# A change to a kernel

A Trainium2 kernel in Tile for eight cores. Each change is traced through the code before it is run; then its result is given, and at the end why.

## The reference

~~~python
import numpy as np
import jax
import jax.numpy as jnp
def _softmax(x, axis=-1):
    return jax.nn.softmax(x, axis=axis)
def _gelu(x):
    return jax.nn.gelu(x, approximate=True)
def _silu(x):
    return jax.nn.silu(x)
def _sigmoid(x):
    return jax.nn.sigmoid(x)
def _layernorm(x, axis=-1, eps=1e-05):
    m = jnp.mean(x, axis=axis, keepdims=True)
    v = jnp.var(x, axis=axis, keepdims=True)
    return (x - m) / jnp.sqrt(v + eps)
def _scatter_add(tgt, idx, src, axis=0):
    return tgt.at[idx].add(src)
def _segment_sum(src, seg, n):
    return jax.ops.segment_sum(src, seg, n)
kernel_name = 'mk_prb_d1_jaxref_r8_0e9f28'
def setup_float32(seed: int=0):
    np.random.seed(seed)
    _w = jnp.asarray
    def _L0_attn_setup():
        import jax, jax.numpy as jnp
        import numpy as np
        N_EMBD = 128
        N_HEAD = 16
        HEAD_DIM = N_EMBD // N_HEAD
        LATENT_DIM = N_EMBD // 2
        B, T = (4, 256)
        key = jax.random.key(0)
        ks = jax.random.split(key, 5)
        def init(k, fan_in, fan_out):
            bound = 1.0 / np.sqrt(fan_in)
            return jax.random.uniform(k, (fan_in, fan_out), jnp.float32, -bound, bound)
        return {'x': jax.random.normal(ks[0], (B, T, N_EMBD), jnp.float32), 'Wc_down': init(ks[1], N_EMBD, LATENT_DIM), 'Wq_up': init(ks[2], LATENT_DIM, N_EMBD), 'Wkv_up': init(ks[3], LATENT_DIM, 2 * HEAD_DIM), 'Wc_proj': init(ks[4], N_EMBD, N_EMBD)}
    _L0_attn_in = _L0_attn_setup()
    def _L0_ffn_setup():
        import jax, jax.numpy as jnp
        import numpy as np
        B, S, D = (2, 256, 128)
        E, K, DFF = (8, 2, 4 * 128)
        EPS_GATE = 1e-08
        EPS_LN = 1e-05
        key = jax.random.key(0)
        ks = jax.random.split(key, 4)
        scaled = lambda k, shape, fan: jax.random.normal(k, shape, jnp.float32) / np.sqrt(fan).astype(np.float32)
        return {'x': jax.random.normal(ks[0], (B, S, D), jnp.float32), 'Wg': scaled(ks[1], (D, E), D), 'bg': jnp.zeros((E,), jnp.float32), 'W1': scaled(ks[2], (E, D, DFF), D), 'b1': jnp.zeros((E, DFF), jnp.float32), 'W2': scaled(ks[3], (E, DFF, D), DFF), 'b2': jnp.zeros((E, D), jnp.float32), 'gamma': jnp.ones((D,), jnp.float32), 'beta': jnp.zeros((D,), jnp.float32)}
    _L0_ffn_in = _L0_ffn_setup()
    _d = {'L0_attn_x': _L0_attn_in['x'], 'L0_attn_Wc_down': _L0_attn_in['Wc_down'], 'L0_attn_Wq_up': _L0_attn_in['Wq_up'], 'L0_attn_Wkv_up': _L0_attn_in['Wkv_up'], 'L0_attn_Wc_proj': _L0_attn_in['Wc_proj'], 'L0_ffn_Wg': _L0_ffn_in['Wg'], 'L0_ffn_bg': _L0_ffn_in['bg'], 'L0_ffn_W1': _L0_ffn_in['W1'], 'L0_ffn_b1': _L0_ffn_in['b1'], 'L0_ffn_W2': _L0_ffn_in['W2'], 'L0_ffn_b2': _L0_ffn_in['b2'], 'L0_ffn_gamma': _L0_ffn_in['gamma'], 'L0_ffn_beta': _L0_ffn_in['beta']}
    _x0 = _d['L0_attn_x']
    _d['L0_attn_x'] = jax.random.normal(jax.random.fold_in(jax.random.key(0), 1), (16, 512, 128), dtype=_x0.dtype)
    del _x0
    return _d
def reference_float32(L0_attn_x, L0_attn_Wc_down, L0_attn_Wq_up, L0_attn_Wkv_up, L0_attn_Wc_proj, L0_ffn_Wg, L0_ffn_bg, L0_ffn_W1, L0_ffn_b1, L0_ffn_W2, L0_ffn_b2, L0_ffn_gamma, L0_ffn_beta):
    def _L0_attn_ref(x, Wc_down, Wq_up, Wkv_up, Wc_proj):
        import jax, jax.numpy as jnp
        import numpy as np
        N_EMBD = 128
        N_HEAD = 16
        HEAD_DIM = N_EMBD // N_HEAD
        LATENT_DIM = N_EMBD // 2
        B, T = (4, 256)
        Bsz, Tlen, C = x.shape
        latent = x @ Wc_down
        q = (latent @ Wq_up).reshape(Bsz, Tlen, N_HEAD, HEAD_DIM)
        kv = latent @ Wkv_up
        k, v = (kv[..., :HEAD_DIM], kv[..., HEAD_DIM:])
        scale = 1.0 / np.sqrt(HEAD_DIM)
        att = jnp.einsum('bthd,bsd->bhts', q, k) * scale
        causal = jnp.tril(jnp.ones((Tlen, Tlen), dtype=bool))
        att = jnp.where(causal[None, None], att, -jnp.inf)
        att = jax.nn.softmax(att, axis=-1)
        y = jnp.einsum('bhts,bsd->bthd', att, v).reshape(Bsz, Tlen, C)
        return y @ Wc_proj
    def _L0_ffn_ref(x, Wg, bg, W1, b1, W2, b2, gamma, beta):
        import jax, jax.numpy as jnp
        import numpy as np
        B, S, D = (2, 256, 128)
        E, K, DFF = (8, 2, 4 * 128)
        EPS_GATE = 1e-08
        EPS_LN = 1e-05
        b, s, d = x.shape
        xf = x.reshape(-1, d)
        T = xf.shape[0]
        num_experts = Wg.shape[1]
        logits = xf @ Wg + bg
        w = jax.nn.softmax(logits, axis=-1)
        top_w, top_idx = jax.lax.top_k(w, K)
        top_w = top_w / (top_w.sum(axis=-1, keepdims=True) + EPS_GATE)
        cw = jnp.zeros((T, num_experts), xf.dtype).at[jnp.arange(T)[:, None], top_idx].add(top_w)
        out = jnp.zeros_like(xf)
        for e in range(num_experts):
            h = jax.nn.gelu(xf @ W1[e] + b1[e], approximate=False)
            y = h @ W2[e] + b2[e]
            out = out + cw[:, e:e + 1] * y
        mu = out.mean(axis=-1, keepdims=True)
        var = out.var(axis=-1, keepdims=True)
        out = (out - mu) / jnp.sqrt(var + EPS_LN) * gamma + beta
        return out.reshape(b, s, d)
    x = L0_attn_x
    xn = _layernorm(x, axis=-1)
    x = x + _L0_attn_ref(xn, L0_attn_Wc_down, L0_attn_Wq_up, L0_attn_Wkv_up, L0_attn_Wc_proj) + _L0_ffn_ref(xn, L0_ffn_Wg, L0_ffn_bg, L0_ffn_W1, L0_ffn_b1, L0_ffn_W2, L0_ffn_b2, L0_ffn_gamma, L0_ffn_beta)
    return x
_drawn_inputs = setup_float32
def setup_float32(seed=0):
    import zlib
    import numpy as np
    out = dict(_drawn_inputs(seed))
    spreads = {'L0_ffn_bg': (0.0, 0.435),
     'L0_ffn_b1': (0.0, 0.8),
     'L0_ffn_b2': (0.0, 0.605),
     'L0_ffn_gamma': (1.0, 0.6),
     'L0_ffn_beta': (0.0, 0.8)}
    factors = {'L0_attn_Wc_down': 3.915,
     'L0_attn_Wq_up': 8.0,
     'L0_attn_Wkv_up': 3.992,
     'L0_attn_Wc_proj': 3.981}
    for name, (base, spread) in spreads.items():
        noise = np.random.default_rng([zlib.crc32(name.encode()), seed]).standard_normal(out[name].shape)
        drawn = base * np.exp(spread * noise) if base else spread * noise
        out[name] = jnp.asarray(drawn.astype(out[name].dtype))
    for name, factor in factors.items():
        out[name] = (out[name] * factor).astype(out[name].dtype)
    return out
def setup_inputs():
    return {k: jnp.asarray(v).astype(jnp.bfloat16) for k, v in setup_float32(0).items()}
def reference(**inputs):
    out = reference_float32(**{k: v.astype(jnp.float32) for k, v in inputs.items()})
    return jax.tree.map(lambda v: v.astype(jnp.bfloat16), out)
~~~

## The kernel

This version passes the check below. Lines that stand in the diff are not repeated here, as marked.

~~~python
import numpy as np
import ml_dtypes
import concourse.bass as bass
import concourse.tile as tile
from concourse import mybir
F32 = mybir.dt.float32
BF = mybir.dt.bfloat16
F16 = mybir.dt.float16
ACTF = mybir.ActivationFunctionType
ALU = mybir.AluOpType
AX = mybir.AxisListType
NB = 2
NT = 4
NTB = NB * NT
# ... lines 15 to 68 stand in the diff
        nc.sync.dma_start(out=bgb[:], in_=ins["L0_ffn_bg"].rearrange("(o e) -> o e", o=1).broadcast_to([128, 8]))
        w1 = wp.tile([128, NE, 512], BF, name="w1")
        nc.sync.dma_start(out=w1[:], in_=ins["L0_ffn_W1"].rearrange("e c f -> c e f"))
        w2 = wp.tile([128, NE, 4, 128], BF, name="w2")
        nc.scalar.dma_start(out=w2[:], in_=ins["L0_ffn_W2"].rearrange("e (k p) c -> p e k c", p=128))
        b1r = wp.tile([32, 128], BF, name="b1r")
        nc.sync.dma_start(out=b1r[:], in_=ins["L0_ffn_b1"].rearrange("e (k p) -> (e k) p", p=128))
        b2 = wp.tile([8, 128], BF, name="b2")
        nc.sync.dma_start(out=b2[:], in_=ins["L0_ffn_b2"][:, :])
        wpj = wp.tile([128, 128], BF, name="wpj")
        nc.sync.dma_start(out=wpj[:], in_=ins["L0_attn_Wc_proj"][:, :])
        gam = wp.tile([128, 128], BF, name="gam")
# ... lines 81 to 87 stand in the diff
        wkrep = wp.tile([64, 16, 8], BF, name="wkrep")
        nc.gpsimd.tensor_copy(out=wkrep[:], in_=wkv[:, None, 0:8].broadcast_to([64, 16, 8]))
        def rstd_of(var_ap, n, tag):
# ... lines 91 to 97 stand in the diff
        for b in range(NB):
            st = kp.tile([128, 4, 6], F32, tag="st")
            mv = kp.tile([128, 4, 2], F32, tag="mv")
            for i in range(4):
                nc.vector.bn_stats(out=st[:, i, :], in_=x_sb[:, 4 * b + i, :])
            for i in range(4):
                nc.vector.bn_aggr(out=mv[:, i, :], in_=st[:, i, :])
            rs = rstd_of(mv[:, :, 1], 4, "x")
# ... lines 106 to 137 stand in the diff
        lg = ap.tile([128, NTB, 8], F32, name="lg")
        nc.vector.tensor_tensor(out=lg[:], in0=gp[:], in1=bgb[:, None, :].broadcast_to([128, NTB, 8]), op=ALU.add)
        mx8 = ap.tile([128, NTB, 8], F32, name="mx8")
        ix8 = ap.tile([128, NTB, 8], mybir.dt.uint32, name="ix8")
        for t in range(NTB):
            nc.vector.max_with_indices(out_max=mx8[:, t, :], out_indices=ix8[:, t, :], in_=lg[:, t, :])
        ixf = ap.tile([128, NTB, 2], F32, name="ixf")
        nc.vector.tensor_copy(out=ixf[:], in_=ix8[:, :, 0:2])
        pe8 = ap.tile([128, NTB, 8], F32, name="pe8")
        nc.vector.tensor_tensor(out=pe8[:], in0=mx8[:], in1=mx8[:, :, 0:1].broadcast_to([128, NTB, 8]), op=ALU.subtract)
        nc.scalar.activation(out=pe8[:], in_=pe8[:], func=ACTF.Exp)
        sm = ap.tile([128, NTB], F32, name="sm")
        nc.vector.tensor_reduce(out=sm[:], in_=pe8[:], axis=AX.X, op=ALU.add)
        rsm = ap.tile([128, NTB], F32, name="rsm")
        nc.vector.reciprocal(out=rsm[:], in_=sm[:])
        w12 = ap.tile([128, NTB, 2], F32, name="w12")
        nc.vector.tensor_tensor(out=w12[:], in0=pe8[:, :, 0:2], in1=rsm[:, :, None].broadcast_to([128, NTB, 2]), op=ALU.mult)
        den = ap.tile([128, NTB], F32, name="den")
        nc.vector.tensor_reduce(out=den[:], in_=w12[:], axis=AX.X, op=ALU.add)
        nc.vector.tensor_scalar(out=den[:], in0=den[:], scalar1=1e-8, scalar2=None, op0=ALU.add)
        nc.vector.reciprocal(out=den[:], in_=den[:])
# ... lines 159 to 165 stand in the diff
        nc.vector.tensor_tensor(out=oh[:], in0=oh[:], in1=w12[:, :, 1:2].broadcast_to([128, NTB, 8]), op=ALU.mult)
# ... lines 167 to 288 stand in the diff
            cc.remote_dma_broadcast_einops(every[:], osb[:].rearrange("p a b -> p (a b)"), remote_sem=recv, repeat="R p f -> S p R f")
            cc.wait_inc(recv, 16, acquire=[every[:]])
        nc.sync.dma_start(out=out.rearrange("(r b) (i p) c -> p r (b i) c", r=8, p=128),
                          in_=every[:].rearrange("p r (g c) -> p r g c", g=NTB))
~~~

## The check

Each version is built for the chip and then run in the instruction-level simulator with its race detector on. The run must end, and the outputs must be finite and agree with the reference within bounds. A version can fail by a data race, a semaphore race, a deadlock, NaN or inf, wrong values, a read of memory that it has not written, or a refusal by the build. The simulator fills memory that was never written with NaN and refuses most reads of bytes that still belong to an earlier tile. Tile gives a tile its slot at its first write; tiles of one tag take their slots in the order in which the code first writes them, while other ready work may be reordered; a deadlock over slots is found when the kernel is built.

## Change 1, to the kernel above

~~~diff
--- before.py
+++ after.py
@@ -15,54 +15,73 @@
 NE = 8
 def input_shard_spec():
     return {"L0_attn_x": (("core_a", "core_b", "hbm"), None, None)}
+BIG = 59904.0
 def _consts(nc):
     ident = np.eye(128, dtype=np.float16)
     p = np.arange(128)
-    sel = np.zeros((128, 4, 128), np.float32)
-    for i in range(4):
-        sel[p % 32 == i, i, :] = -1.0
-    e = np.zeros((128, 4, 128), np.float32)
-    mk = np.zeros((128, 4, 128), np.float32)
-    mk2 = np.zeros((128, 4, 128), np.float32)
-    s = np.arange(128)
+    r = np.arange(32)
+    em = np.zeros((128, 4, 128), np.float32)
     for a in range(4):
-        e[p, a, 32 * a + p % 32] = 1.0
-        mk2[:, a, :] = np.where(s[None, :] < (32 * a + p % 32)[:, None], -1e30, 0.0)
-        mk[:, a, :] = np.where(s[None, :] > (32 * a + p % 32)[:, None], -1e30, 0.0)
-    big = np.concatenate([sel.reshape(128, -1), e.reshape(128, -1), mk.reshape(128, -1), mk2.reshape(128, -1)], 1)
+        em[p, a, 32 * a + p % 32] = 1.0
+    tri1 = np.where(r[None, :] > (p % 32)[:, None], -1e30, 0.0)
+    tri2 = np.where(r[None, :] < (p % 32)[:, None], -1e30, 0.0)
+    big = np.concatenate([em.reshape(128, -1), tri1, tri2], 1)
     pm = np.zeros((128, 16), np.float32)
-    for i in range(4):
+    for i in range(3):
         pm[(p // 8) % 4 == i, i] = 1.0
-    pm[:, 4:12] = np.arange(8)[None, :]
-    pm[:, 12] = -0.5
-    return (nc.inline_tensor(ident, name="c_ident"),
+        pm[p % 32 == 24 + i, 3 + i] = -1.0
+    pm[:, 6:14] = np.arange(8)[None, :]
+    pm[:, 14] = -0.5
+    t = np.arange(128)
+    dm = np.zeros((128, 128), np.float16)
+    ind = np.zeros((4, 512), np.float16)
+    wx = np.zeros((4, 2, 128), np.float32)
+    for a in range(4):
+        dm[p % 32 == 28 + a, :] = np.where(t // 32 > a, -BIG, 0.0)[None, :]
+        ind[a] = np.tile(t // 32 == a, 4)
+        wx[a, :, p % 32 == 28 + a] = BIG
+    ih = np.concatenate([ident, dm], 1)
+    return (nc.inline_tensor(ih, name="c_ih"),
             nc.inline_tensor(big.astype(ml_dtypes.bfloat16), name="c_big"),
-            nc.inline_tensor(pm, name="c_pm"))
+            nc.inline_tensor(pm, name="c_pm"),
+            nc.inline_tensor(ind, name="c_ind"),
+            nc.inline_tensor(wx.astype(ml_dtypes.bfloat16).reshape(4, 256), name="c_wx"))
 def kernel(tc, ins, outs):
     nc = tc.nc
     out = outs[0]
-    d_ident, d_big, d_pm = _consts(nc)
+    d_ih, d_big, d_pm, d_ind, d_wx = _consts(nc)
     x_d = ins["L0_attn_x"]
     with tc.sbuf_pool(name="w", bufs=1) as wp, tc.sbuf_pool(name="act", bufs=1) as ap, \
             tc.sbuf_pool(name="work", bufs=3) as kp, tc.sbuf_pool(name="pp", bufs=2) as pp, \
             tc.psum_pool(name="ps", bufs=1) as ps:
         x_sb = ap.tile([128, NTB, 128], BF, name="x_sb")
         xv = x_d.rearrange("b (i p) c -> p (b i) c", p=128)
-        nc.sync.dma_start(out=x_sb[:, 0:4, :], in_=xv[:, 0:4, :])
-        nc.scalar.dma_start(out=x_sb[:, 4:8, :], in_=xv[:, 4:8, :])
+        for h in range(4):
+            (nc.sync if h % 2 == 0 else nc.scalar).dma_start(out=x_sb[:, 2 * h:2 * h + 2, :], in_=xv[:, 2 * h:2 * h + 2, :])
         pm = wp.tile([128, 16], F32, name="pm")
         nc.sync.dma_start(out=pm[:], in_=d_pm[:, :])
-        ident = wp.tile([128, 128], F16, name="ident")
-        nc.scalar.dma_start(out=ident[:], in_=d_ident[:, :])
+        cih = wp.tile([128, 2, 128], F16, name="cih")
+        nc.scalar.dma_start(out=cih[:], in_=d_ih[:, :].rearrange("p (a b) -> p a b", a=2))
+        ident, dm = cih[:, 0], cih[:, 1]
         wc = wp.tile([128, 64], BF, name="wc")
         nc.sync.dma_start(out=wc[:], in_=ins["L0_attn_Wc_down"][:, :])
         wq = wp.tile([64, 128], BF, name="wq")
         nc.scalar.dma_start(out=wq[:], in_=ins["L0_attn_Wq_up"][:, :])
         wkv = wp.tile([64, 16], BF, name="wkv")
         nc.sync.dma_start(out=wkv[:], in_=ins["L0_attn_Wkv_up"][:, :])
-        cbig = wp.tile([128, 4, 4, 128], BF, name="cbig")
-        nc.scalar.dma_start(out=cbig[:], in_=d_big[:, :].rearrange("p (a b c) -> p a b c", a=4, b=4))
-        sel, em, mk, mk2 = cbig[:, 0], cbig[:, 1], cbig[:, 2], cbig[:, 3]
+        latT = ap.tile([68, NB, 512], F16, name="latT")
+        wqx = wp.tile([68, 2, 4, 32], BF, name="wqx")
+        nc.gpsimd.memset(wqx[0:64], 0.0)
+        for b in range(NB):
+            nc.scalar.dma_start(out=latT[64:68, b, :], in_=d_ind[:, :])
+        nc.scalar.dma_start(out=wqx[64:68], in_=d_wx[:, :].rearrange("p (x j r) -> p x j r", x=2, j=4))
+        cbig = wp.tile([128, 576], BF, name="cbig")
+        nc.scalar.dma_start(out=cbig[:], in_=d_big[:, :])
+        em = cbig[:, 0:512].rearrange("p (a t) -> p a t", a=4)
+        tri1, tri2 = cbig[:, 512:544], cbig[:, 544:576]
+        wqv = wq[:].rearrange("p (j i d) -> p j i d", j=4, i=4)
+        nc.gpsimd.tensor_copy(out=wqx[0:64, 0, :, 0:24].rearrange("p j (i d) -> p j i d", i=3), in_=wqv[:, :, 0:3, :])
+        nc.gpsimd.tensor_copy(out=wqx[0:64, 1, :, 0:8], in_=wqv[:, :, 3, :])
         wg = wp.tile([128, 8], BF, name="wg")
         nc.sync.dma_start(out=wg[:], in_=ins["L0_ffn_Wg"][:, :])
         bgb = wp.tile([128, 8], BF, name="bgb")
@@ -81,7 +100,7 @@
         nc.sync.dma_start(out=gam[:], in_=ins["L0_ffn_gamma"].rearrange("(o e) -> o e", o=1).broadcast_to([128, 128]))
         bet = wp.tile([128, 128], BF, name="bet")
         nc.sync.dma_start(out=bet[:], in_=ins["L0_ffn_beta"].rearrange("(o e) -> o e", o=1).broadcast_to([128, 128]))
-        m_all = ap.tile([128, NTB, 128], F16, name="m_all")
+        m_all = ap.tile([128, NTB, 160], F16, name="m_all")
         nc.gpsimd.memset(m_all[:], 0.0)
         vaug = ap.tile([128, NTB, 16], F16, name="vaug")
         nc.gpsimd.memset(vaug[:], 1.0)
@@ -91,7 +110,7 @@
             t = kp.tile([128, n], F32, tag="ve" + tag, name="ve" + tag)
             nc.vector.tensor_scalar(out=t[:], in0=var_ap, scalar1=1e-5, scalar2=None, op0=ALU.add)
             r = kp.tile([128, n], F32, tag="rs" + tag, name="rs" + tag)
-            nc.gpsimd.tensor_tensor(out=r[:], in0=t[:], in1=pm[:, 12:13].broadcast_to([128, n]), op=ALU.pow)
+            nc.gpsimd.tensor_tensor(out=r[:], in0=t[:], in1=pm[:, 14:15].broadcast_to([128, n]), op=ALU.pow)
             return r
         xn = ap.tile([128, NTB, 128], F16, name="xn")
         xT = ap.tile([128, NTB, 128], F16, name="xT")
@@ -106,32 +125,36 @@
             for i in range(4):
                 nc.vector.tensor_scalar(out=xn[:, 4 * b + i, :], in0=x_sb[:, 4 * b + i, :], scalar1=mv[:, i, 0:1],
                                         scalar2=rs[:, i:i + 1], op0=ALU.subtract, op1=ALU.mult)
-            tp = ps.tile([128, 4, 128], F16, tag="misc", bufs=2, name="tp")
+            tp = ps.tile([128, 4, 128], F16, tag="s2", bufs=3, name="tp")
             for i in range(4):
                 nc.tensor.transpose(out=tp[:, i, :], in_=xn[:, 4 * b + i, :], identity=ident[:])
             nc.scalar.copy(out=xT[:, 4 * b:4 * b + 4, :], in_=tp[:])
-        latT = ap.tile([64, NB, 512], F16, name="latT")
-        qT = ap.tile([128, NB, 512], F16, name="qT")
+        qx = ap.tile([128, 2, NB, 512], F16, name="qx")
         krep = ap.tile([128, NB, 512], F16, name="krep")
-        km = ap.tile([128, 4, NB, 512], F16, name="km")
+        km = ap.tile([128, 3, NB, 512], F16, name="km")
+        kd = ap.tile([128, 3, NB, 512], F16, name="kd")
         for b in range(NB):
-            lp = ps.tile([64, 512], F32, tag="misc", bufs=2, name="lp")
+            lp = ps.tile([64, 512], F32, tag="s2", bufs=3, name="lp")
             nc.tensor.matmul(lp[:], lhsT=wc[:], rhs=xT[:, 4 * b:4 * b + 4, :], start=True, stop=True)
-            nc.scalar.copy(out=latT[:, b, :], in_=lp[:])
-            qp = ps.tile([128, 512], F32, tag="s1", bufs=3, name="qp")
-            nc.tensor.matmul(qp[:], lhsT=wq[:], rhs=latT[:, b, :], start=True, stop=True)
-            nc.scalar.copy(out=qT[:, b, :], in_=qp[:])
-            kq = ps.tile([128, 512], F32, tag="s1", bufs=3, name="kq")
-            nc.tensor.matmul(kq[:], lhsT=wkrep[:].rearrange("p a b -> p (a b)"), rhs=latT[:, b, :], start=True, stop=True)
+            nc.scalar.copy(out=latT[0:64, b, :], in_=lp[:])
+            qp = ps.tile([128, 2, 512], F32, tag="s1", bufs=2, name="qp")
+            for v in range(2):
+                nc.tensor.matmul(qp[:, v, :], lhsT=wqx[:, v].rearrange("p j r -> p (j r)"), rhs=latT[:, b, :], start=True, stop=True)
+            nc.scalar.copy(out=qx[:, :, b, :], in_=qp[:])
+            kq = ps.tile([128, 512], F32, tag="s2", bufs=3, name="kq")
+            nc.tensor.matmul(kq[:], lhsT=wkrep[:].rearrange("p a b -> p (a b)"), rhs=latT[0:64, b, :], start=True, stop=True)
             nc.vector.tensor_copy(out=krep[:, b, :], in_=kq[:])
-            for i in range(4):
-                nc.vector.tensor_scalar(out=km[:, i, b, :], in0=krep[:, b, :], scalar1=pm[:, i:i + 1], scalar2=None, op0=ALU.mult)
-            vp = ps.tile([128, 4, 8], F32, tag="misc", bufs=2, name="vp")
-            for i in range(4):
-                nc.tensor.matmul(vp[:, i, :], lhsT=latT[:, b, 128 * i:128 * i + 128], rhs=wkv[:, 8:16],
+            for i in range(3):
+                nc.vector.tensor_scalar(out=km[:, i, b, :], in0=krep[:, b, :], scalar1=pm[:, i:i + 1], scalar2=pm[:, 3 + i:4 + i],
+                                        op0=ALU.mult, op1=ALU.add)
+                nc.gpsimd.tensor_tensor(out=kd[:, i, b, :].rearrange("p (k s) -> p k s", k=4), in0=km[:, i, b, :].rearrange("p (k s) -> p k s", k=4),
+                                        in1=dm[:, None, :].broadcast_to([128, 4, 128]), op=ALU.add)
+            vp = ps.tile([128, 4, 8], F32, tag="s2", bufs=3, name="vp")
+            for i in range(4):
+                nc.tensor.matmul(vp[:, i, :], lhsT=latT[0:64, b, 128 * i:128 * i + 128], rhs=wkv[:, 8:16],
                                  start=(i == 0), stop=(i == 3), skip_group_check=True)
             nc.vector.tensor_copy(out=vaug[:, 4 * b:4 * b + 4, 0:8], in_=vp[:])
-        gp = ps.tile([128, NTB, 8], F32, tag="misc", bufs=2, name="gp")
+        gp = ps.tile([128, NTB, 8], F32, tag="s2", bufs=3, name="gp")
         for t in range(NTB):
             nc.tensor.matmul(gp[:, t, :], lhsT=xT[:, t, :], rhs=wg[:], start=(t == 0), stop=(t == NTB - 1),
                              skip_group_check=True)
@@ -159,7 +182,7 @@
         nc.vector.tensor_tensor(out=w12[:], in0=w12[:], in1=den[:, :, None].broadcast_to([128, NTB, 2]), op=ALU.mult)
         cw = ap.tile([128, NTB, 8], F32, name="cw")
         oh = ap.tile([128, NTB, 8], F32, name="oh")
-        io8 = pm[:, None, 4:12].broadcast_to([128, NTB, 8])
+        io8 = pm[:, None, 6:14].broadcast_to([128, NTB, 8])
         nc.vector.tensor_tensor(out=cw[:], in0=ixf[:, :, 0:1].broadcast_to([128, NTB, 8]), in1=io8, op=ALU.is_equal)
         nc.vector.tensor_tensor(out=cw[:], in0=cw[:], in1=w12[:, :, 0:1].broadcast_to([128, NTB, 8]), op=ALU.mult)
         nc.vector.tensor_tensor(out=oh[:], in0=ixf[:, :, 1:2].broadcast_to([128, NTB, 8]), in1=io8, op=ALU.is_equal)
@@ -167,122 +190,206 @@
         nc.vector.tensor_tensor(out=cw[:], in0=cw[:], in1=oh[:], op=ALU.add)
         cwh = ap.tile([128, NTB, 8], F16, name="cwh")
         nc.vector.tensor_copy(out=cwh[:], in_=cw[:])
-        cwt_p = ps.tile([8, NTB, 128], F16, tag="misc", bufs=2, name="cwt_p")
+        cwt_p = ps.tile([8, NTB, 128], F16, tag="s2", bufs=3, name="cwt_p")
         for t in range(NTB):
             nc.tensor.transpose(out=cwt_p[:, t, :], in_=cwh[:, t, :], identity=ident[:])
         cwT = ap.tile([8, NTB, 128], F16, name="cwT")
         nc.vector.tensor_copy(out=cwT[:], in_=cwt_p[:])
         b1h = ap.tile([32, 128], F16, name="b1h")
         nc.vector.tensor_copy(out=b1h[:], in_=b1r[:])
-        b1p = ps.tile([128, 32], F16, tag="misc", bufs=2, name="b1p")
+        b1p = ps.tile([128, 32], F16, tag="s2", bufs=3, name="b1p")
         nc.tensor.transpose(out=b1p[:], in_=b1h[:], identity=ident[0:32, 0:32])
         b1T = ap.tile([128, 32], F32, name="b1T")
         nc.vector.tensor_copy(out=b1T[:], in_=b1p[:])
         acc = ap.tile([128, NTB, 128], F32, name="acc")
-        def ffn(b):
-            for e in range(NE):
-                hT = kp.tile([128, 4, 512], BF, tag="hT", bufs=2, name="hT")
+        hTs = {}
+        def ffn_h(e, b):
+            if b == 0:
+                hTs[e] = kp.tile([128, 4, NB, 512], BF, tag="hT", bufs=2, name="hT")
+            for k in range(4):
+                hp = ps.tile([128, 512], F32, tag="s2", bufs=3, name="hp")
+                nc.tensor.matmul(hp[:], lhsT=w1[:, e, 128 * k:128 * k + 128], rhs=xT[:, 4 * b:4 * b + 4, :],
+                                 start=True, stop=True)
+                nc.scalar.activation(out=hTs[e][:, k, b, :], in_=hp[:], func=ACTF.Gelu, bias=b1T[:, 4 * e + k:4 * e + k + 1])
+        def ffn_y(e):
+            hT = hTs.pop(e)
+            yp = ps.tile([128, NTB, 128], F32, tag="s1", bufs=2, name="yp")
+            for t in range(NTB):
                 for k in range(4):
-                    hp = ps.tile([128, 512], F32, tag="s2", bufs=3, name="hp")
-                    nc.tensor.matmul(hp[:], lhsT=w1[:, e, 128 * k:128 * k + 128], rhs=xT[:, 4 * b:4 * b + 4, :],
-                                     start=True, stop=True)
-                    nc.scalar.activation(out=hT[:, k, :], in_=hp[:], func=ACTF.Gelu, bias=b1T[:, 4 * e + k:4 * e + k + 1])
-                yp = ps.tile([128, 4, 128], F32, tag="s1", bufs=3, name="yp")
-                for t in range(4):
-                    for k in range(4):
-                        nc.tensor.matmul(yp[:, t, :], lhsT=hT[:, k, 128 * t:128 * t + 128], rhs=w2[:, e, k, :],
-                                         start=(t == 0 and k == 0), stop=(t == 3 and k == 3), skip_group_check=True)
-                cwb = cw[:, 4 * b:4 * b + 4, e:e + 1].broadcast_to([128, 4, 128])
-                if e == 0:
-                    nc.vector.tensor_tensor(out=acc[:, 4 * b:4 * b + 4, :], in0=yp[:], in1=cwb, op=ALU.mult)
-                else:
-                    tm = kp.tile([128, 4, 128], F32, tag="tm", bufs=2, name="tm")
-                    nc.vector.tensor_tensor(out=tm[:], in0=yp[:], in1=cwb, op=ALU.mult)
-                    nc.gpsimd.tensor_tensor(out=acc[:, 4 * b:4 * b + 4, :], in0=acc[:, 4 * b:4 * b + 4, :], in1=tm[:], op=ALU.add)
-            bp = ps.tile([128, 4, 128], F32, tag="s1", bufs=3, name="bp")
-            for t in range(4):
-                nc.tensor.matmul(bp[:, t, :], lhsT=cwT[:, 4 * b + t, :], rhs=b2[:], start=(t == 0), stop=(t == 3),
+                    nc.tensor.matmul(yp[:, t, :], lhsT=hT[:, k, t // 4, 128 * (t % 4):128 * (t % 4) + 128], rhs=w2[:, e, k, :],
+                                     start=(t % 4 == 0 and k == 0), stop=(t % 4 == 3 and k == 3), skip_group_check=True)
+            cwb = cw[:, :, e:e + 1].broadcast_to([128, NTB, 128])
+            if e == 0:
+                nc.vector.tensor_tensor(out=acc[:], in0=yp[:], in1=cwb, op=ALU.mult)
+            else:
+                tm = kp.tile([128, NTB, 128], F32, tag="tm", bufs=2, name="tm")
+                nc.vector.tensor_tensor(out=tm[:], in0=yp[:], in1=cwb, op=ALU.mult)
+                nc.gpsimd.tensor_tensor(out=acc[:], in0=acc[:], in1=tm[:], op=ALU.add)
+        def ffn_end():
+            bp = ps.tile([128, NTB, 128], F32, tag="s1", bufs=2, name="bp")
+            for t in range(NTB):
+                nc.tensor.matmul(bp[:, t, :], lhsT=cwT[:, t, :], rhs=b2[:], start=(t % 4 == 0), stop=(t % 4 == 3),
                                  skip_group_check=True)
-            a4 = acc[:, 4 * b:4 * b + 4, :]
-            nc.vector.tensor_tensor(out=a4, in0=a4, in1=bp[:], op=ALU.add)
-            st = kp.tile([128, 4, 6], F32, tag="st")
-            mv = kp.tile([128, 4, 2], F32, tag="mv")
-            for t in range(4):
-                nc.vector.bn_stats(out=st[:, t, :], in_=acc[:, 4 * b + t, :])
-            for t in range(4):
+            nc.vector.tensor_tensor(out=acc[:], in0=acc[:], in1=bp[:], op=ALU.add)
+            st = kp.tile([128, NTB, 6], F32, tag="st8", bufs=1)
+            mv = kp.tile([128, NTB, 2], F32, tag="mv8", bufs=1)
+            for t in range(NTB):
+                nc.vector.bn_stats(out=st[:, t, :], in_=acc[:, t, :])
+            for t in range(NTB):
                 nc.vector.bn_aggr(out=mv[:, t, :], in_=st[:, t, :])
-            rs = rstd_of(mv[:, :, 1], 4, "x")
-            for t in range(4):
-                nc.vector.tensor_scalar(out=acc[:, 4 * b + t, :], in0=acc[:, 4 * b + t, :], scalar1=mv[:, t, 0:1],
+            rs = rstd_of(mv[:, :, 1], NTB, "f")
+            for t in range(NTB):
+                nc.vector.tensor_scalar(out=acc[:, t, :], in0=acc[:, t, :], scalar1=mv[:, t, 0:1],
                                         scalar2=rs[:, t:t + 1], op0=ALU.subtract, op1=ALU.mult)
-            nc.gpsimd.tensor_tensor(out=a4, in0=a4, in1=gam[:, None, :].broadcast_to([128, 4, 128]), op=ALU.mult)
-            nc.gpsimd.tensor_tensor(out=a4, in0=a4, in1=bet[:, None, :].broadcast_to([128, 4, 128]), op=ALU.add)
-            nc.gpsimd.tensor_tensor(out=a4, in0=a4, in1=x_sb[:, 4 * b:4 * b + 4, :], op=ALU.add)
+            nc.gpsimd.tensor_tensor(out=acc[:], in0=acc[:], in1=gam[:, None, :].broadcast_to([128, NTB, 128]), op=ALU.mult)
+            nc.gpsimd.tensor_tensor(out=acc[:], in0=acc[:], in1=bet[:, None, :].broadcast_to([128, NTB, 128]), op=ALU.add)
+            nc.gpsimd.tensor_tensor(out=acc[:], in0=acc[:], in1=x_sb[:], op=ALU.add)
         osb = ap.tile([128, NTB, 128], BF, name="osb")
-        def attn(b, tb):
+        def kvar(i):
+            return 0 if i == 3 else i
+        def qvar(i):
+            return 1 if i == 3 else 0
+        def s1_job(b, tb, i0, J0):
             g = 4 * b + tb
             L = 128 * (tb + 1)
             hpb = 512 // L
-            nsb = tb + 1
             q0 = 128 * tb
-            for i0 in range(0, 4, hpb):
-                for J in range(4):
-                    r = slice(32 * J, 32 * J + 32)
-                    s1 = ps.tile([128, 512], F32, tag="s1", bufs=3, name="s1")
-                    for u in range(hpb):
-                        nc.tensor.matmul(s1[:, u * L:(u + 1) * L], lhsT=qT[r, b, q0:q0 + 128], rhs=km[r, i0 + u, b, 0:L],
-                                         start=(u == 0), stop=False, skip_group_check=True)
-                    for u in range(hpb):
-                        for a in range(4):
-                            nc.tensor.matmul(s1[:, u * L + L - 128 + 32 * a:u * L + L], lhsT=em[r, a, :], rhs=mk[r, a, 32 * a:128],
-                                             start=False, stop=(u == hpb - 1 and a == 3), skip_group_check=True)
-                    c0 = 32 * J + i0
-                    nc.vector.tensor_reduce(out=m_all[:, g, c0:c0 + hpb],
-                                            in_=s1[:, 0:hpb * L].rearrange("p (u l) -> p u l", l=L), axis=AX.X, op=ALU.max)
-            mp = ps.tile([128, 128], F16, tag="misc", bufs=2, name="mp")
-            nc.tensor.transpose(out=mp[:], in_=m_all[:, g, :], identity=ident[:])
-            mT = kp.tile([128, 128], F16, tag="mT", name="mT")
-            nc.vector.tensor_copy(out=mT[:], in_=mp[:])
-            P = pp.tile([128, nsb, 16, 128], BF, tag="P", name="P")
-            yp = ps.tile([128, 16, 9], F32, tag="misc", bufs=2, name="ya")
-            first = True
-            for sb in range(nsb):
-                for J in range(4):
-                    r = slice(32 * J, 32 * J + 32)
-                    s2 = ps.tile([128, 4, 128], F32, tag="s2", bufs=3, name="s2")
-                    for i in range(4):
-                        nc.tensor.matmul(s2[:, i, :], lhsT=km[r, i, b, 128 * sb:128 * sb + 128], rhs=qT[r, b, q0:q0 + 128],
-                                         start=(i == 0), stop=False, skip_group_check=True)
-                    if sb == tb:
-                        for a in range(4):
-                            n = 32 * (a + 1)
-                            nc.tensor.matmul(s2[:, :, 0:n], lhsT=em[r, a, :], rhs=mk2[r, a:a + 1, 0:n].broadcast_to([32, 4, n]),
-                                             start=False, stop=False, skip_group_check=True)
-                    for i in range(4):
-                        nc.tensor.matmul(s2[:, i, :], lhsT=sel[r, i, :], rhs=mT[r, :], start=False, stop=(i == 3),
-                                         skip_group_check=True)
-                    pj = P[:, sb, 4 * J:4 * J + 4, :]
-                    nc.scalar.activation(out=pj, in_=s2[:], func=ACTF.Exp, scale=float(1.0 / np.sqrt(8.0)))
-                    for i in range(4):
-                        nc.tensor.matmul(yp[:, 4 * J + i, :], lhsT=P[:, sb, 4 * J + i, :], rhs=vaug[:, 4 * b + sb, 0:9],
-                                         start=first, stop=(sb == tb and J == 3 and i == 3), skip_group_check=True)
-                        first = False
+            s1 = ps.tile([128, 2, 512], F32, tag="s1", bufs=2, name="s1")
+            rr = [slice(32 * (J0 + j), 32 * (J0 + j) + 32) for j in range(2)]
+            for u in range(hpb):
+                i = i0 + u
+                if tb > 0:
+                    for j in range(2):
+                        nc.tensor.matmul(s1[:, j, u * L:u * L + L - 128], lhsT=qx[rr[j], qvar(i), b, q0:q0 + 128],
+                                         rhs=km[rr[j], kvar(i), b, 0:L - 128], start=(u == 0), stop=False, skip_group_check=True)
+                for j in range(2):
+                    nc.tensor.matmul(s1[:, j, u * L + L - 128:u * L + L], lhsT=qx[rr[j], qvar(i), b, q0:q0 + 128],
+                                     rhs=kd[rr[j], kvar(i), b, L - 128:L], start=(tb == 0 and u == 0), stop=False, skip_group_check=True)
+            sv = s1[:, :, 0:hpb * L].rearrange("p j (u l) -> p j u l", l=L)
+            for a in range(4):
+                c = L - 128 + 32 * a
+                for j in range(2):
+                    nc.tensor.matmul(sv[:, j, :, c:c + 32], lhsT=em[rr[j], a, :], rhs=tri1[rr[j], None, :].broadcast_to([32, hpb, 32]),
+                                     start=False, stop=(a == 3), skip_group_check=True)
+            nc.vector.tensor_reduce(out=m_all[:, g, 24 + 32 * J0:88 + 32 * J0].rearrange("p (j r) -> p j r", j=2)[:, :, i0:i0 + hpb], in_=sv, axis=AX.X, op=ALU.max)
+        def m_job(b, tb):
+            g = 4 * b + tb
+            mp = ps.tile([128, 2, 128], F16, tag="s2", bufs=3, name="mp")
+            nc.tensor.transpose(out=mp[:, 0, :], in_=m_all[:, g, 0:128], identity=ident[:])
+            nc.tensor.transpose(out=mp[:, 1, :], in_=m_all[:, g, 3:131], identity=ident[:])
+            q2 = kp.tile([128, 2, 128], F16, tag="q2", name="q2")
+            nc.vector.tensor_tensor(out=q2[:], in0=mp[:], in1=qx[:, :, b, 128 * tb:128 * tb + 128], op=ALU.add)
+            return q2
+        def s2_job(b, tb, sb, J0, q2, P):
+            src = kd if sb == tb else km
+            rr = [slice(32 * (J0 + j), 32 * (J0 + j) + 32) for j in range(2)]
+            ts = []
+            for j in range(2):
+                s2 = ps.tile([128, 4, 128], F32, tag="s2", bufs=3, name="s2")
+                ts.append(s2)
+            for i in range(4):
+                for j in range(2):
+                    nc.tensor.matmul(ts[j][:, i, :], lhsT=src[rr[j], kvar(i), b, 128 * sb:128 * sb + 128], rhs=q2[rr[j], qvar(i), :],
+                                     start=(i == 0), stop=(sb != tb and i == 3), skip_group_check=True)
+            if sb == tb:
+                for a in range(4):
+                    for j in range(2):
+                        nc.tensor.matmul(ts[j][:, :, 32 * a:32 * a + 32], lhsT=em[rr[j], a, :],
+                                         rhs=tri2[rr[j], None, :].broadcast_to([32, 4, 32]), start=False, stop=(a == 3), skip_group_check=True)
+            for j in range(2):
+                nc.scalar.activation(out=P[:, sb, 4 * (J0 + j):4 * (J0 + j) + 4, :], in_=ts[j][:], func=ACTF.Exp,
+                                     scale=float(1.0 / np.sqrt(8.0)))
+        def pv_job(b, tb, sb, P, ya):
+            for h in range(16):
+                nc.tensor.matmul(ya[:, h, :], lhsT=P[:, sb, h, :], rhs=vaug[:, 4 * b + sb, 0:9],
+                                 start=(sb == 0 and h == 0), stop=(sb == tb and h == 15), skip_group_check=True)
+        def fin_job(b, tb, ya):
+            g = 4 * b + tb
             rl = kp.tile([128, 16], F32, tag="rl", name="rl")
-            nc.vector.reciprocal(out=rl[:], in_=yp[:, :, 8])
+            nc.vector.reciprocal(out=rl[:], in_=ya[:, :, 8])
             yn = kp.tile([128, 16, 8], F16, tag="yn", name="yn")
-            nc.vector.tensor_tensor(out=yn[:], in0=yp[:, :, 0:8], in1=rl[:, :, None].broadcast_to([128, 16, 8]), op=ALU.mult)
-            yt_p = ps.tile([128, 128], F16, tag="misc", bufs=2, name="yt_p")
+            nc.vector.tensor_tensor(out=yn[:], in0=ya[:, :, 0:8], in1=rl[:, :, None].broadcast_to([128, 16, 8]), op=ALU.mult)
+            yt_p = ps.tile([128, 128], F16, tag="s2", bufs=3, name="yt_p")
             nc.tensor.transpose(out=yt_p[:], in_=yn[:].rearrange("p a b -> p (a b)"), identity=ident[:])
             yT = kp.tile([128, 128], F16, tag="yT", name="yT")
             nc.vector.tensor_copy(out=yT[:], in_=yt_p[:])
-            op = ps.tile([128, 128], F32, tag="misc", bufs=2, name="op")
+            op = ps.tile([128, 128], F32, tag="s2", bufs=3, name="op")
             nc.tensor.matmul(op[:], lhsT=yT[:], rhs=wpj[:], start=True, stop=True)
             nc.vector.tensor_tensor(out=osb[:, g, :], in0=op[:], in1=acc[:, g, :], op=ALU.add)
-        ffn(0)
-        ffn(1)
-        for b in range(NB):
-            for tb in range(NT):
-                attn(b, tb)
+        steps = [(b, tb) for tb in (3, 2, 1, 0) for b in range(NB)]
+        s1q = []
+        for n, (b, tb) in enumerate(steps):
+            hpb = 4 // (tb + 1)
+            groups = [(i0, J0) for i0 in range(0, 4, hpb) for J0 in (0, 2)]
+            for (i0, J0) in groups:
+                s1q.append((n, i0, J0))
+        ffq = [(e, b) for e in range(NE) for b in range(NB)]
+        tD, tA = 0.0, 0.0
+        LAG = 2
+        n2, sub2 = 0, 0
+        s1_left = {n: sum(1 for q in s1q if q[0] == n) for n in range(len(steps))}
+        s1_done_at = {}
+        emitted = 0
+        st2 = {}
+        pend_pv = []
+        ffn_done = False
+        y_pend = None
+        while s1q or n2 < len(steps) or ffq:
+            ready2 = n2 < len(steps) and n2 in s1_done_at and (emitted - s1_done_at[n2] >= LAG or not s1q)
+            if s1q and (tD <= tA or (not ready2 and not ffq)):
+                n, i0, J0 = s1q.pop(0)
+                b, tb = steps[n]
+                s1_job(b, tb, i0, J0)
+                emitted += 1
+                hpb = 4 // (tb + 1)
+                tD += 1.15 if tb != 2 else 0.9
+                s1_left[n] -= 1
+                if s1_left[n] == 0:
+                    s1_done_at[n] = emitted
+                    st2[n] = m_job(b, tb)
+                    tD += 0.35
+                continue
+            if ready2:
+                b, tb = steps[n2]
+                if sub2 == 0:
+                    P = pp.tile([128, 4, 16, 128], BF, tag="P", name="P")
+                    ya = ps.tile([128, 16, 9], F32, tag="ya", bufs=1, name="ya")
+                sb, J0 = sub2 // 2, 2 * (sub2 % 2)
+                s2_job(b, tb, sb, J0, st2[n2], P)
+                tA += 1.0
+                if pend_pv:
+                    pend_pv.pop(0)()
+                if sub2 % 2 == 1:
+                    def f(b=b, tb=tb, sb=sb, P=P, ya=ya):
+                        pv_job(b, tb, sb, P, ya)
+                        if sb == tb:
+                            fin_job(b, tb, ya)
+                    pend_pv.append(f)
+                    if sb == tb:
+                        tD += 1.0
+                sub2 += 1
+                if sub2 == 2 * (tb + 1):
+                    sub2 = 0
+                    n2 += 1
+                continue
+            if ffq:
+                e, b = ffq.pop(0)
+                ffn_h(e, b)
+                tA += 2.3
+                if y_pend is not None and b == 0:
+                    ffn_y(y_pend)
+                    tD += 1.2
+                    y_pend = None
+                if b == 1:
+                    y_pend = e
+                if not ffq:
+                    ffn_y(y_pend)
+                    ffn_end()
+                    tD += 7
+                continue
+            tA = tD + 0.01
+        for f in pend_pv:
+            f()
         every = ap.tile([128, 8, NTB * 128], BF, name="every")
         with tc.collective(replica_groups=[list(range(8))], shared_outs=[every[:]], sems=1) as cc:
             (recv,) = cc.sems
~~~

### Trace

1. Hunks in order.
 - `_consts`: new em, tri1, tri2, pm columns, dm, ind, wx; `BIG = 59904.0`.
 - Loads: x_sb in four DMAs, `cih`, `latT` widened to 68 partitions, `wqx`, a flat `cbig`.
 - `m_all` grows to 160 columns; `pm[:, 14:15]` is the exponent in `rstd_of`.
 - Projections: `qx`, `km` and `kd` replace `qT` and the four-way `km`; "misc" tiles move to tag "s2", and "s1" gets bufs=2 with two-bank tiles.
 - Router: `pm[:, None, 6:14]`; cwt_p and b1p move to "s2".
 - FFN split into `ffn_h`, `ffn_y`, `ffn_end`, over `hTs`, `acc`, `tm`.
 - Attention split into s1, m, s2, pv and fin jobs; tags q2, P, ya.
 - A Python scheduler replaces `ffn(0)`, `ffn(1)` and the `attn` loops.

2. PSUM space. "s1" is `[128, 2, 512]` F32, 4 KiB, two banks, times 2 bufs = 4 banks; `yp` and `bp` at `[128, NTB, 128]` F32 are also 4 KiB. "s2" has 3 banks; its largest, `cwt_p`, is 8*128*2 = 2048 B. "ya" is 16*9*4 = 576 B, one bank. The sum is 4+3+1 = 8 banks, the whole PSUM, which fits. In `yp`, `start=(t % 4 == 0 and k == 0)` fires at t=0 and t=4, one per bank. The Trainium skill's PSUM page says such a start clears the bits of that bank, so the second leaves the first bank alone.

3. Mask and maximum rows. Is every row of the 32-row block defined and consistent? Rows 0..23 of `qx` variant 0 hold heads 0..2; variant 1 puts head 3 in rows 0..7. `nc.gpsimd.memset(wqx[0:64], 0.0)` zeroes the rest and the DMA fills 64:68. Rows 28+a get BIG from wx times `ind`. `kd` there holds -BIG where s//32 > a, so a query of block a gets about -3.6e9 on later key blocks. BIG is 117*512, exact in bf16 and below the fp16 maximum. The diagonal block is closed by `tri1`, or by `tri2` for the transposed scores. No unwritten byte is read.

4. Does the maximum reach the right row? `m_all` column 24+32J+i receives head i of group J. For J0=2 the slice 88:152 lies inside 160. The transpose of 0:128 puts m_i on row 24+i, where `km` i has -1 from `pm[p % 32 == 24 + i, 3 + i]`. The transpose of 3:131 puts column 27 on row 24, so head 3 meets the -1 of `km` 0. That transpose also places m_0..m_2 on rows 21..23, but `km` 0 is zero on rows 8..23. In variant 0, m_3 lands on row 27, also zero in `km`. This closes.

5. Row tiles and banks. In `s1_job`, j=0 and j=1 use different 32-row strips. The skill's PSUM page warns that different row tiles must not write one bank together. Here j selects `s1[:, j, ...]`, one bank each, and `ts[j]` is a separate tile. In the tb=3 case L=512, hpb=1: columns 0:384 start with `start=(u == 0)`, and the diagonal 384:512 then has start False and overwrites cleared bits. In the tb=0 case the start sits at u=0 on the diagonal write. Both are sound.
 `q2` adds `mp` (PSUM) and `qx` (SBUF), so only one PSUM input is used.

6. Slots. hT has bufs=2: `ffn_h(e,0)` precedes `ffn_y(e-1)`, while `ffn_y(e-2)` was emitted after `ffn_h(e-1,0)`, so two tiles are live at most. For ya with bufs=1, the next ya is first written in a `pv_job` emitted after the earlier `fin_job`, since `pend_pv` is a FIFO. Could q2, at bufs=3, run too far ahead? s1 work per step (9.55 for tb=3, 7.55 for tb=2) is dearer than s2 work (8, 6), and ready s2 work goes before FFN work, so the lead stays near two steps. No cycle is seen.

7. Scheduler by hand, as (tD, tA).
 - s1 gives 1.15; `ffn_h(0,0)` gives tA 2.3; two s1 jobs give 3.45; `ffn_h(0,1)` gives 4.6; two s1 give 5.75.
 - `ffn_h(1,0)` gives tA 6.9 and `ffn_y(0)` gives tD 6.95; `ffn_h(1,1)` gives 9.2; two s1 give 9.25.
 - `ffn_h(2,0)` gives 11.5 and `ffn_y(1)` gives 10.45. The eighth s1 job completes n=0: `s1_done_at[0]` = 8, tD 11.95.
 - `ffn_h(2,1)` gives 13.8; two s1 of n=1 give tD 14.25 with emitted=10. Now `ready2` is true for n2=0, because 10-8 >= LAG.
 - The eight s2 jobs of n=0 interleave with s1 of n=1, which completes at emitted=16, tD 21.5. The last s2 job gives tA 21.8, tD 22.5, and the closure for sb=3 is in `pend_pv`.
 - n=1 is not ready (16-16 < 2). `ffn_h(3,0)` gives tA 24.1 and `ffn_y(2)` runs; s1 makes emitted 17. `ffn_h(3,1)` gives 26.4; s1 jobs bring emitted to 20 and tD to 27.3.
 - Now `ready2` holds for n=1. Its first `s2_job` runs and then `pend_pv.pop(0)()` calls `pv_job` and `fin_job(0, 3, ya)`.

8. What does that `fin_job` read? Its last line is `nc.vector.tensor_tensor(out=osb[:, g, :], in0=op[:], in1=acc[:, g, :], op=ALU.add)` with g=3. At that point `acc` holds only `ffn_y(0)`, `ffn_y(1)` and `ffn_y(2)`. Eight entries of `ffq` remain, so experts 3..7, `bp`, the layer norm, gamma, beta and `x_sb` are all still to come.
 Could Tile wait for the final value? It tracks dependencies in the order traced: the read follows the third write, and later updates of `acc` wait for it as write-after-read. That is an ordered read of a partial sum, so no race is reported.

9. Is it mended later? `ffn_done = False` is set and never tested, neither by `ready2` nor by `fin_job`. After the loop only `for f in pend_pv: f()` runs, then `osb[:]` is broadcast. The printed code writes `osb` nowhere else, so block g=3 keeps the partial value. Every other block whose `fin_job` precedes `ffn_end` suffers the same.
 The values are finite: `acc[:]` was fully written by the e=0 multiply, so no NaN and no unwritten read arises.

10. Weighing. Space, masks, row tiles and slots close on the printed lines. The early read of `acc` is fixed by the Python emission order, hence certain on every schedule. It drops five experts, the normalisation and the residual x from at least one of eight token blocks, far beyond rounding. The forecast is that the kernel builds, runs to its end and gives finite but wrong outputs.

Verdict before the run: it gives wrong values (chance of passing: 3 in 100).

### Result

The version gave wrong values.

~~~text
AssertionError: relative error 1.464428e-01 > 2e-2
assert 0.14644278799365518 < 0.02
~~~

## Trying a fix

Steps 8 and 9 found this fault: the relative error 1.464428e-01 against 2e-2 fits the early `acc[:, g, :]` read in `fin_job`. The repair must add `acc` only after `ffn_end`; one add after the `pend_pv` loop keeps the interleaving.

~~~diff
--- before.py
+++ after.py
@@ -246,4 +246,5 @@
             nc.gpsimd.tensor_tensor(out=acc[:], in0=acc[:], in1=x_sb[:], op=ALU.add)
         osb = ap.tile([128, NTB, 128], BF, name="osb")
+        oat = ap.tile([128, NTB, 128], F32, name="oat")
         def kvar(i):
             return 0 if i == 3 else i
@@ -316,5 +317,5 @@
             op = ps.tile([128, 128], F32, tag="s2", bufs=3, name="op")
             nc.tensor.matmul(op[:], lhsT=yT[:], rhs=wpj[:], start=True, stop=True)
-            nc.vector.tensor_tensor(out=osb[:, g, :], in0=op[:], in1=acc[:, g, :], op=ALU.add)
+            nc.vector.tensor_copy(out=oat[:, g, :], in_=op[:])
         steps = [(b, tb) for tb in (3, 2, 1, 0) for b in range(NB)]
         s1q = []
@@ -391,4 +392,5 @@
         for f in pend_pv:
             f()
+        nc.vector.tensor_tensor(out=osb[:], in0=oat[:], in1=acc[:], op=ALU.add)
         every = ap.tile([128, 8, NTB * 128], BF, name="every")
         with tc.collective(replica_groups=[list(range(8))], shared_outs=[every[:]], sems=1) as cc:
~~~

The loop cannot end before `ffq` is empty, so `ffn_end` precedes the final add, and the eight `fin_job` calls fill `oat`. `oat` costs 4 KiB per partition, and the printed tiles sum to roughly 130 KiB, so space holds. F32 adds no rounding. The `op` tile is freed without waiting for `acc`, which only removes a dependency. The remaining risk is a mask or maximum fault hidden behind the wrong sum; the printed rows close. Chance of passing: 91 in 100.

The patched version passed the check.

The run confirms that one add after the `pend_pv` loop brings the values within bounds and that `oat` fits; the patched version was not run on a chip. The patch cures the fault and keeps the interleaving. It gives up 4 KiB per partition and the add per block: no part of `osb` is formed before all eight are ready. Setting `ffn_done` to True after `ffn_end()` and testing it in `ready2` would also put the read after the last write, but then no `s2_job` could be emitted among the FFN jobs; that variant was not run, and its lead on the q2 slots would need a new check. Testing the flag alone would not do: it stays False, so `n2` would never advance and the Python loop would not end.

## Why change 1 failed

Tile tracks dependencies in traced order: a read takes what earlier-traced writes left, and later updates of the same bytes wait for it. It orders the accesses that the Python code emits and cannot know that a later write holds the intended value. In the older kernel `ffn(0)` and `ffn(1)` stood before every `attn(b, tb)`, so each read of `acc` was traced after its last write. A chip would be harmed too, since the program itself adds a partial sum; not run there.

The trace in hindsight. The forecast was right, by the true cause. Steps 7 to 9 decided it: they follow `tD` and `tA` to the first `fin_job` and find that nothing corrects its block later.

Step 6 judges the lead of the q2 tiles only roughly ("near two steps"); the run reached its numeric comparison, so no slot deadlock stopped the build. The closures on masks, maximum rows and PSUM space fit the patched version, which keeps those lines and passed. The trace named no second fault.

To carry over. When a cost-driven Python scheduler replaces a fixed sequence, run its counters by hand until the first consumer of an accumulated buffer is emitted, and check that the last producer, here `ffn_end()`, is emitted before it on every path.
